# A change to a kernel

A Trainium2 kernel in raw Bass. Each change is traced through the code before it is run; then its result is given, and at the end why.

## The inputs

From the reference program:

~~~python
kernel_name = 'mk_vit_tower_postln_d1_tok_img768_r4_80e2cc'
~~~

The reference program's inputs, by name, type and shape:

~~~text
x: float32 [32, 3, 96, 96]
L0_tok_W: float32 [192, 768]
L0_tok_b: float32 [192]
L0_attn_qv_w: float32 [192, 384]
L0_attn_k_w: float32 [192, 192]
L0_attn_proj_w: float32 [192, 192]
L0_attn_proj_b: float32 [192]
L0_attn_ln_g: float32 [192]
L0_attn_ln_b: float32 [192]
L0_attn_fc1_w: float32 [192, 48]
L0_attn_fc1_b: float32 [48]
L0_attn_fc2_w: float32 [48, 24]
L0_attn_fc2_b: float32 [24]
L0_ffn_ln1_g: float32 [192]
L0_ffn_ln1_b: float32 [192]
L0_ffn_qkv_w: float32 [192, 576]
L0_ffn_qkv_b: float32 [576]
L0_ffn_proj_w: float32 [192, 192]
L0_ffn_proj_b: float32 [192]
L0_ffn_ln2_g: float32 [192]
L0_ffn_ln2_b: float32 [192]
L0_ffn_gate_w: float32 [192, 8]
L0_ffn_w1: float32 [8, 192, 768]
L0_ffn_b1: float32 [8, 768]
L0_ffn_w2: float32 [8, 768, 192]
L0_ffn_b2: float32 [8, 192]
~~~

## The kernel

This version passes the check below. Parts that the changes do not touch are left out, as marked.

~~~python
from contextlib import ExitStack
import concourse.bass as bass
from concourse import mybir
ALU = mybir.AluOpType
ACT = mybir.ActivationFunctionType
F32 = mybir.dt.float32
F16 = mybir.dt.float16
I32, U32 = mybir.dt.int32, mybir.dt.uint32
BF16 = mybir.dt.bfloat16
AX_X = mybir.AxisListType.X
B, N, C = 32, 36, 192
NREF = 10
BM = B - NREF
HEADS, HD = 12, 16
JB = 3
T = JB * N
NT = -(-B // JB)
NTOK = NT * T
MT = -(-BM // JB)
KF = 6
HF = C // 2
E1, E2 = C // 4, C // 8
STEPS = 3
EXP, HID = 8, 768
HJ = HID // 128
EPS = 1e-5
SCALE = float(HD) ** -0.5
COS_EPS = 1e-8
FIRST_REF = BM * N - (MT - 1) * T
LAST = B * N - (NT - 1) * T
CHUNKS = [(0, 4), (4, 4), (8, 3)]
P = 128
W = C + 2
CAP = -(-B * N // P) * P
NTILE = 2 * B * N // P + EXP - 1
RING, YB = 8, 3
WB = 3
PACK = 7
GROUPS = ((0, 2), (2, 5), (5, 8), (8, 11))
PAIR = 2 * HD
GB = C // PAIR
GR = GB // 2
OB = 3
ZEROS = [(z, min(NT, EXP * CAP // 96 - z)) for z in range(0, EXP * CAP // 96, NT)]
PIECES = 3 * EXP
NPACK = -(-NTILE // PACK)
HG, H3 = 4, 3
GW = H3 * HD
VW = JB * GW + JB
OG = 256
V_TOKB, V_APB, V_ALG, V_ALB = range(4)
G_DIFF, G_LN1, G_LN2 = range(3)
def vit_kernel(nc, d, out):
    with ExitStack() as ctx:
        def sb(name, shape, dt=F32):
            return ctx.enter_context(nc.sbuf_tensor(name, shape, dt))
        def sem(name):
            return ctx.enter_context(nc.semaphore(name))
        bank = [ctx.enter_context(nc.psum_tensor(f"bank{i}", [128, 512], F32)) for i in range(4)]
        wide = ctx.enter_context(nc.psum_tensor("wide", [128, 4, 512], F32))
        bank += [wide[:, r] for r in range(4)]
        xT = sb("xT", [128, NT, KF, T])
        tokw = sb("tokw", [128, KF, C])
        vecs_all = sb("vecs", [P, 4, C])
        vecs = vecs_all[0:T]
        gains = sb("gains", [HF, 3, 2, 2])
        fc1 = sb("fc1", [HF, 2, E1])
        fc1b = sb("fc1b", [E1, 1])
        fc2 = sb("fc2", [E1, E2])
        fc2b = sb("fc2b", [T, E2])
        kw = sb("kw", [HF, 2, C])
        wqv = sb("wqv", [P, 2, 2 * C])
        wq = sb("wq", [P, 2, C])
        wqT = sb("wqT", [HF, 2, C])
# ... lines 75 to 81 left out
        ident = sb("ident", [P, P])
        sel = sb("sel", [T, 2, T])
        pairm = sb("pairm", [P, PAIR])
        rowm = sb("rowm", [T, 4])
        bdm = sb("bdm", [HF, 2, HF])
# ... lines 87 to 90 left out
        hT_all = sb("hT", [P, 2, NTOK])
        hT = hT_all[0:HF]
        e1T_all = sb("e1T", [P, NTOK])
        e1T = e1T_all[0:E1]
        ex = sb("ex", [T, NT, E2])
        exs = sb("exs", [T, NT, E2])
        nrm = sb("nrm", [T, NT])
        rb = sb("rb", [T, E2])
        cosm = sb("cosm", [T, MT])
        th = sb("th", [T, MT])
        mask = sb("mask", [T, MT])
        mask2 = sb("mask2", [T, MT])
        gbd = sb("gbd", [HF, 2, HF])
        xs_all = sb("xs", [P, NT, C])
        xs = xs_all[0:T]
        xTs = sb("xTs", [P, 2, 2, T])
        spare = xT[:].rearrange("p t k n -> p (t k n)")
        qp = spare[0:T, 0:384].rearrange("p (b c) -> p b c", b=2)
        vm = spare[0:T, 384:1536].rearrange("p (b j c) -> p b j c", b=2, j=JB)
        qTb = spare[:, 1536:1968].rearrange("p (b u t) -> p b u t", b=2, u=2)
        osb = spare[0:T, 1968:1968 + OB * JB * C].rearrange("p (b j c) -> p b j c", b=OB, j=JB)
        oc = spare[0:T, 3696:4464].rearrange("p (b c) -> p b c", b=4)
        kref = spare[0:T, 2832:3600].rearrange("p (b c) -> p b c", b=4)
        stage = [spare[:, 4464:4464 + HJ * C], spare[:, 4464 + HJ * C:4464 + 2 * HJ * C]]
        stage += [hT_all[:].rearrange("p k n -> p (k n)")[:, b * HJ * C:(b + 1) * HJ * C] for b in range(2)]
        rm = sb("rm", [P, 2, 2, JB, PAIR])
# ... lines 117 to 121 left out
        nhalf = sb("nhalf", [P, 1])
# ... lines 123 to 141 left out
        row = sb("row", [T, NT, W + 1])
# ... lines 143 to 156 left out
        to = sb("to", [T, 2])
# ... lines 158 to 162 left out
        ones8 = sb("ones8", [P, EXP])
# ... lines 164 to 167 left out
        of = sb("of", [P, 3, NTILE])
# ... lines 169 to 181 left out
        xh, xl = sb("xh", [P, 2, 2, P], F16), sb("xl", [P, 2, 2, P], BF16)
        def slot_at(place, dt):
            return place[:, 0:HID].bitcast(dt).rearrange("p (k n) -> p k n", k=2)
        w1s = [(slot_at(tokw[:].rearrange("p k c -> p (k c)"), F16), slot_at(e1T_all[:], BF16)),
# ... lines 186 to 193 left out
        srt_dram = nc.dram_tensor("srt_dram", [EXP * CAP, W], F32, kind="Internal").ap()
        y_dram = nc.dram_tensor("y_dram", [2 * NTOK, C], F32, kind="Internal").ap()
        SCR = MT
        scratch = nc.dram_tensor("scratch", [SCR, JB * HEADS * N * HD], F32, kind="Internal").ap()
        tile_in = [sem(f"tile_in{t}") for t in range(NT)]
        tokw_in = sem("tokw_in")
        early_in = sem("early_in")
        attn_in = sem("attn_in")
        ffn_in = sem("ffn_in")
        w1_in = [sem(f"w1_in{b}") for b in range(WB)]
# ... lines 204 to 206 left out
        o_stored = [sem(f"o_stored{i}") for i in range(2)]
        oc_loaded = [sem(f"oc_loaded{i}") for i in range(4)]
        S = {}
        for name in ("tok_psum h_ready hT_psum hT_ready e1_psum e1_ready ex_psum sq_ready nrm_ready "
                     "exn_ready rb_psum cos_ready th_ready k_psum k_ready g_psum g_ready wqg_psum wqg_ready "
                     "xs_ready normed hm_ready xT_psum xT_ready qT_psum qv_psum qp_ready vm_ready qT_ready r_psum rm_ready o_psum "
                     "o_ready ocT_psum ocT_ready y_psum y_read var_ready std_ready pool_chain "
# ... lines 214 to 221 left out
        NI = STEPS * MT
        def moments_of(p):
            return p if p <= NI - 4 else 2 * p - (NI - 4)
        def first_of(t):
            return NI - 3 + 2 * t if t < 3 else NI + 3 + (t - 3 if t < 4 else 2 * t - 7)
        def second_of(t):
            return NI + 5 + 2 * t if t + 4 < NT else NI + NT + t
        def turn_of(q):
            return 3 + q
        def hid_turn(i, j):
            return i * (HJ // 2) + j // 2
        def hid_block(i, j):
            return bank[2 + hid_turn(i, j) % 4][:, (j % 2) * P:(j % 2 + 1) * P]
        def hid_pair(i, j):
            return bank[2 + hid_turn(i, j) % 4][:, 0:2 * P]
        def expert_of(engine, loaded, i):
            if i % PACK == 0:
                loaded[0] = engine.value_load(packs[0:1, i // PACK:i // PACK + 1], min_val=0, max_val=EXP ** PACK - 1)
            return (loaded[0] >> 3 * (i % PACK)) & EXP - 1
        def weights(q, low):
            e, k = q // 3, q % 3
            if k < 2:
                return (w1h, w1l)[low][:, e, k, :], stage[q % 4][:, 0:HID]
            return (w2h, w2l)[low][:, e].rearrange("p j c -> p (j c)"), stage[q % 4]
        EARLY = ["vecs", "fc1", "fc1b", "fc2", "fc2b", "ident", "sel", "rowm", "kw", "wqT", "bdm"]
        DIFF = ["wq", "wqv", "pairm", "wpa", "gains"]
        FFN = ["wqk", "wvo", "amask", "gate", "route", "rank"]
        tiles = dict(gains=gains, vecs=vecs, fc1=fc1, fc1b=fc1b, fc2=fc2, fc2b=fc2b, ident=ident, sel=sel, rowm=rowm,
                     kw=kw, wqT=wqT, bdm=bdm, wq=wq, wqv=wqv, pairm=pairm, wpa=wpa,
                     wqk=wqk, wvo=wvo, amask=amask, gate=gate, route=route, rank=rank)
        @block.sync
        def _(sp):
            sp.dma_start(tokw[:], d["tokw"]).then_inc(tokw_in, 16)
            for t in range(2):
                sp.dma_start(xT[:, t], d["xT"][t]).then_inc(tile_in[t], 16)
            for name in EARLY:
                sp.dma_start(tiles[name][:], d[name]).then_inc(early_in, 16)
            for t in range(2, NT):
                sp.dma_start(xT[:, t], d["xT"][t]).then_inc(tile_in[t], 16)
            for name in DIFF:
                sp.dma_start(tiles[name][:], d[name]).then_inc(attn_in, 16)
            for name in FFN:
                sp.dma_start(tiles[name][:], d[name]).then_inc(ffn_in, 16)
            sp.wait_ge(S["tok_psum"], NT)
            for i in range(NI + 1):
                if i < NI:
                    sp.wait_ge(S["o_ready"], i + 1)
# ... lines 269 to 278 left out
                for q in range(PIECES):
                    if (turn_of(q - 4) if q >= 4 else 0) != i:
                        continue
                    if q == 2:
                        sp.wait_ge(S["e1_psum"], len(CHUNKS))
                        sp.wait_ge(S["k_psum"], 4)
                    if q >= 4:
                        sp.wait_ge(S["low_ready"], q - 3)
# ... lines 287 to 293 left out
            def expert_weights(i):
                e = expert_of(sp, loaded, i)
                if i >= WB:
                    sp.wait_ge(S["hid_psum"], HJ // 2 * (i - WB + 1))
                for o, w in zip(w1s[i % WB], (w1h, w1l)):
                    sp.dma_start(o, w[:, bass.ds(e, 1)].rearrange("p a k n -> p (a k) n")).then_inc(w1_in[i % WB], 16)
            def sorted_rows(i):
                place = sp.value_load(row_i[0:1, i:i + 1], min_val=0, max_val=EXP * CAP - P)
                if i >= RING:
                    sp.wait_ge(S["srtT_psum"], i - RING + 1)
                    sp.wait_ge(S["ydst_ready"], i - RING + 1)
                sp.dma_start(xsrt[:, i % RING], srt_dram[bass.ds(place, P)]).then_inc(srt_in[i % RING], 16)
            loaded = [None]
            sp.wait_ge(S["exp_ready"], 1)
# ... lines 308 to 316 left out
            for b in range(YB):
                sp.wait_ge(y_stored[b], 16 * len(range(b, NTILE, YB)))
            for t in range(NT):
                n = T if t < NT - 1 else LAST
                sp.dma_start(yab[0:n, t].rearrange("p k c -> p (k c)"),
                             y_dram[2 * t * T:2 * (t * T + n)].rearrange("(p k) c -> p (k c)", k=2)).then_inc(tile_in[t], 16)
            out_tiles = out.rearrange("b n c -> (b n) c")
            for t in range(NT):
# ... lines 325 to 329 left out
        def _(pe):
            def mm(o, l, r, start=True, stop=True):
                return nc.tensor.matmul(o, l, r, start=start, stop=stop)
            def turn(o, i):
                for f in range(2):
                    last = nc.tensor.transpose(o[:, f, :], i[:, f * HF:(f + 1) * HF], ident[0:T, 0:T])
                return last
            def halves(b):
                return bank[b][0:HF, 0:2 * T].rearrange("p (f t) -> p f t", f=2)
            halves2 = bank[0][0:HF, 2 * T:4 * T].rearrange("p (f t) -> p f t", f=2)
            pe.wait_ge(tokw_in, 16)
            for t in range(NT + 1):
                if t == 1:
                    pe.wait_ge(early_in, 16 * len(EARLY))
                if t < NT:
                    pe.wait_ge(tile_in[t], 16)
                    if t >= 2:
                        pe.wait_ge(S["h_ready"], t - 1)
                    for k in range(KF):
                        last = mm(bank[t % 2][0:T, 0:C], xT[:, t, k, :], tokw[:, k, :], k == 0, k == KF - 1)
                    last.then_inc(S["tok_psum"], 1)
                if t >= 1:
                    pe.wait_ge(S["h_ready"], t)
                    if t >= 3:
                        pe.wait_ge(S["hT_ready"], t - 2)
                    turn(halves(2 + (t - 1) % 2), h[:, t - 1]).then_inc(S["hT_psum"], 1)
            for c, (t0, n) in enumerate(CHUNKS):
                pe.wait_ge(S["hT_ready"], t0 + n)
                for k in range(2):
                    last = mm(bank[4 + c][0:E1, 0:n * T], fc1[:, k, :], hT[:, k, t0 * T:(t0 + n) * T], k == 0, k == 1)
                last.then_inc(S["e1_psum"], 1)
            for i in range(4):
                t = MT - 1 + i
                for k in range(2):
                    last = mm(bank[i][0:T, 0:C], hT[:, k, t * T:(t + 1) * T], kw[:, k, :], k == 0, k == 1)
                last.then_inc(S["k_psum"], 1)
            pe.wait_ge(S["e1_ready"], len(CHUNKS))
            for t in range(NT):
                last = mm(bank[7][0:T, t * E2:(t + 1) * E2], e1T[:, t * T:(t + 1) * T], fc2[:])
            last.then_inc(S["ex_psum"], 1)
            pe.wait_ge(S["k_ready"], 4)
            for f in range(2):
                for i in range(4):
                    rows = T if i < 3 else LAST
                    a = kref[0:rows, i, f * HF:(f + 1) * HF]
                    last = mm(bank[2][0:HF, f * HF:(f + 1) * HF], a, a, i == 0, i == 3)
            last.then_inc(S["g_psum"], 1)
            pe.wait_ge(S["g_ready"], 1)
            for k in range(2):
                for f in range(2):
                    last = mm(bank[3][0:HF, k * C + f * HF:k * C + (f + 1) * HF],
                              wqT[:, f, k * HF:(k + 1) * HF], gbd[:, f, :])
            last.then_inc(S["wqg_psum"], 1)
            pe.wait_ge(S["exn_ready"], 1)
            for i in range(4):
                rows = T if i < 3 else LAST
                last = mm(bank[6][0:T, 0:E2], sel[0:rows, int(i > 0), :], ex[0:rows, MT - 1 + i, :], i == 0, i == 3)
            last.then_inc(S["rb_psum"], 1)
            def to_features(i):
                if i < MT:
                    pe.wait_ge(S["xs_ready"], i + 1)
                else:
                    pe.wait_ge(S["normed"], i - MT + 1)
                if i >= 1:
                    pe.wait_ge(S["xT_ready"], i)
                if i >= 7:
                    pe.wait_ge(S["ocT_ready"], i - 6)
                turn(halves(0), xs[:, i % MT]).then_inc(S["xT_psum"], 1)
            to_features(0)
            pe.wait_ge(attn_in, 16 * len(DIFF))
            pe.wait_ge(S["pad_ready"], 1)
            pe.wait_ge(S["wqg_ready"], 1)
            for i in range(NI + 5):
                q, p = i - 1, i - 5
                if p >= 0:
                    pe.wait_ge(oc_loaded[p % 4], 16 * (p // 4 + 1))
                    pe.wait_ge(S["xT_ready"], min(i + 1, NI))
                    if p >= 1:
                        pe.wait_ge(S["ocT_ready"], p)
                    turn(halves2, oc[:, p % 4]).then_inc(S["ocT_psum"], 1)
                if i + 1 < NI:
                    to_features(i + 1)
# ... lines 412 to 453 left out
            def to_columns(t):
                pe.wait_ge(S["x1_ready"], t + 1)
                turn(halves(0), x1[:, t % 2]).then_inc(S["x1T_psum"], 1)
            def logits(t):
                pe.wait_ge(S["xnT_ready"], t + 1)
                for k in range(2):
                    last = mm(bank[6][0:T, 160:160 + EXP], xnT[:, k, t * T:(t + 1) * T], gate[:, k, :], k == 0, k == 1)
                last.then_inc(S["lg_psum"], 1)
            def ranks(t):
                pe.wait_ge(S["chosen_ready"], t + 1)
                mm(bank[6][0:T, 176:176 + EXP], rank[:, 0, 0:T], chosen[:, t % 2])
                mm(bank[6][:, 192:192 + EXP], rank[:, 1, :], chosen[:, t % 2]).then_inc(S["rank_psum"], 1)
# ... lines 466 to 481 left out
                    def features(a):
                        for u in range(2):
                            for k in range(2):
                                last = mm(bank[1 + a][:, u * T:(u + 1) * T], wqk[:, a, k, u, :], x1T[:, i % 2, k, :], k == 0, k == 1)
                        return last
# ... lines 487 to 558 left out
            def srtT(b):
                return bank[b][0:HF, 0:2 * P].rearrange("p (k n) -> p k n", k=2)
            def columns_of(i):
                pe.wait_ge(srt_in[i % RING], 16 * (i // RING + 1))
                if i >= 2:
                    pe.wait_ge(S["srtT_ready"], i - 1)
                for f in range(2):
                    last = nc.tensor.transpose(srtT(i % 2)[:, f, :], xsrt[:, i % RING, f * HF:(f + 1) * HF], ident[:])
                last.then_inc(S["srtT_psum"], 1)
# ... lines 568 to 606 left out
            def start_sum(t):
                n = T if t < NT - 1 else LAST
                mm(bank[t % 8][0:n, 0:C], ident[0:n, 0:n], base[0:n, t], True, False)
# ... lines 610 to 617 left out
            for t in range(NT):
                n = T if t < NT - 1 else LAST
                pe.wait_ge(tile_in[t], 32)
                if t >= 8:
                    pe.wait_ge(S["out_ready"], t - 7)
# ... lines 623 to 627 left out
        def _(act):
            def copy(o, i):
                return nc.scalar.activation(o, i, ACT.Copy)
            def halves(b):
                return bank[b][0:HF, 0:2 * T].rearrange("p (f t) -> p f t", f=2)
            halves2 = bank[0][0:HF, 2 * T:4 * T].rearrange("p (f t) -> p f t", f=2)
            for t in range(NT):
                act.wait_ge(S["hT_psum"], t + 1)
                copy(hT[:, :, t * T:(t + 1) * T], halves(2 + t % 2)).then_inc(S["hT_ready"], 1)
            for c, (t0, n) in enumerate(CHUNKS):
                act.wait_ge(S["e1_psum"], c + 1)
                nc.scalar.activation(e1T[:, t0 * T:(t0 + n) * T], bank[4 + c][0:E1, 0:n * T], ACT.Gelu, bias=fc1b[:, 0:1]).then_inc(S["e1_ready"], 1)
            act.wait_ge(S["zeros_ready"], 1)
            blank = row[0:96].rearrange("p t w -> p (t w)")
            for z, n in ZEROS:
                nc.scalar.dma_start(srt_dram[z * 96:(z + n) * 96].rearrange("(p r) w -> p (r w)", p=96),
                                    blank[:, 0:n * W]).then_inc(S["zeroed"], 16)
            for i in range(4):
                act.wait_ge(S["k_psum"], i + 1)
                src = bank[i][0:T, 0:C]
                if i == 0:
                    nc.scalar.activation(kref[:, i, :], src, ACT.Copy, scale=rowm[:, 3:4]).then_inc(S["k_ready"], 1)
                else:
                    copy(kref[:, i, :], src).then_inc(S["k_ready"], 1)
            act.wait_ge(S["sq_ready"], 1)
            nc.scalar.activation(nrm[:], nrm[:], ACT.Sqrt).then_inc(S["nrm_ready"], 1)
            act.wait_ge(S["cos_ready"], 1)
            nc.scalar.activation(th[:], cosm[:], ACT.Tanh, scale=12.5).then_inc(S["th_ready"], 1)
            def affine(o, i, which):
                for f in range(2):
                    last = nc.scalar.activation(o[:, f], i[:, f], ACT.Identity, scale=gains[:, which, 0, f:f + 1], bias=gains[:, which, 1, f:f + 1])
                return last
            def from_turn(i):
                act.wait_ge(S["xT_psum"], i + 1)
                if i >= 2:
                    act.wait_ge(S["qv_psum"], i - 1)
                if i < MT:
                    last = copy(xTs[0:HF, i % 2], halves(0))
                else:
                    last = affine(xTs[0:HF, i % 2], halves(0), G_DIFF)
                last.then_inc(S["xT_ready"], 1)
            def normalise(p):
                n = moments_of(p)
                act.wait_ge(S["std_ready"], n + 1)
                act.wait_ge(S["xT_psum"], p + 1)
                nc.scalar.activation(xs[:, p % MT], yb[:, p % 2], ACT.Identity, scale=rstd[0:T, n % 4:n % 4 + 1],
                                     bias=shift[:, n % 4:n % 4 + 1]).then_inc(S["normed"], 1)
            from_turn(0)
            for i in range(NI + 6):
                q, p = i - 1, i - 5
                if 0 <= p < NI:
                    act.wait_ge(S["ocT_psum"], p + 1)
                    act.wait_ge(S["xT_psum"], min(i + 2, NI))
                    if p >= 1:
                        act.wait_ge(S["y_psum"], p)
                    copy(ocT[0:HF], halves2).then_inc(S["ocT_ready"], 1)
                if i + 1 < NI:
                    from_turn(i + 1)
                if i >= 6:
                    normalise(i - 6)
                if i < NT:
                    if i < MT:
                        act.wait_ge(S["xs_ready"], i + 1)
                    nc.scalar.activation(h[:, i], h[:, i], ACT.Copy, scale=mask2[:, i:i + 1] if i < MT else 2.0).then_inc(S["hm_ready"], 1)
                for w in (w for w in range(PIECES) if turn_of(w) == i):
                    act.wait_ge(piece_in[w % 4], 16 * (w // 4 + 1))
# ... lines 694 to 708 left out
            def columns(t):
                act.wait_ge(S["x1T_psum"], t + 1)
                if 0 <= t - 4 < NT:
                    act.wait_ge(S["xnT_psum"], t - 3)
                if t >= 2:
                    act.wait_ge(S["av_psum"], t - 1)
                affine(x1T[0:HF, t % 2], halves(0), G_LN1).then_inc(S["x1T_ready"], 1)
            def row_norm(o, x, r, b, n):
                return nc.scalar.activation(o, x, ACT.Identity, scale=r[0:T, n % 4:n % 4 + 1], bias=b[:, n % 4:n % 4 + 1])
# ... lines 718 to 766 left out
            def srtT_affine(i):
                act.wait_ge(S["srtT_psum"], i + 1)
                if i >= 2:
                    act.wait_ge(S["xl_ready"], i - 1)
                affine(x32[:, i % 2], bank[i % 2][0:HF, 0:2 * P].rearrange("p (k n) -> p k n", k=2), G_LN2).then_inc(S["srtT_ready"], 1)
# ... lines 772 to 788 left out
        def _(dve):
            V = nc.vector
# ... lines 791 to 793 left out
            def link(ins):
                chain[0] += 1
                ins.then_inc(S["dve_chain"], 1)
                dve.wait_ge(S["dve_chain"], chain[0])
            def vec(v):
                return vecs[:, v, :]
            def moments(x):
                b = n_ln[0] % 2
                if n_ln[0] >= 2:
                    dve.wait_ge(S["var_ready"], n_ln[0] - 1)
                if n_ln[0] >= 4:
                    dve.wait_ge(S["std_ready"], n_ln[0] - 3)
                link(V.bn_stats(stats[0:x.shape[0], b], x))
                n_ln[0] += 1
                V.bn_aggr(mv[0:x.shape[0], (n_ln[0] - 1) % 4], stats[0:x.shape[0], b]).then_inc(S["var_ready"], 1)
                return n_ln[0] - 1
            def centred(o, x, n, r=rstd):
                rows = x.shape[0]
                return V.tensor_scalar(o, x, mv[0:rows, n % 4, 0:1], r[0:rows, n % 4:n % 4 + 1], ALU.subtract, ALU.mult)
# ... lines 813 to 821 left out
            link(V.memset(ones8[:], 1.0))
            link(V.memset(ends[:, 0:1], 0.0))
            link(V.memset(ydst[:], 1 << 20))
            dve.wait_ge(early_in, 16 * len(EARLY))
            for t in range(NT):
                dve.wait_ge(S["tok_psum"], t + 1)
                V.tensor_tensor(h[:, t], bank[t % 2][0:T, 0:C], vec(V_TOKB), ALU.add).then_inc(S["h_ready"], 1)
            dve.wait_ge(S["ex_psum"], 1)
            link(V.tensor_tensor(ex[:], bank[7][0:T, 0:NT * E2].rearrange("p (t e) -> p t e", t=NT),
                                 fc2b[:, None, :].broadcast_to([T, NT, E2]), ALU.add))
            link(V.tensor_tensor(exs[:], ex[:], ex[:], ALU.mult))
            V.tensor_reduce(nrm[:], exs[:], AX_X, ALU.add).then_inc(S["sq_ready"], 1)
            dve.wait_ge(S["g_psum"], 1)
            V.tensor_tensor(gbd[:], bank[2][0:HF, 0:C].rearrange("p (f c) -> p f c", f=2),
                            bdm[:, 1:2, :].broadcast_to([HF, 2, HF]), ALU.mult).then_inc(S["g_ready"], 1)
            dve.wait_ge(S["wqg_psum"], 1)
            dve.wait_ge(attn_in, 16 * len(DIFF))
            V.tensor_copy(wqv[0:HF, :, 0:C], bank[3][0:HF, 0:2 * C].rearrange("p (k c) -> p k c", k=2)).then_inc(S["wqg_ready"], 1)
            dve.wait_ge(S["nrm_ready"], 1)
            link(V.tensor_scalar(nrm[:], nrm[:], COS_EPS, None, ALU.max))
            link(V.reciprocal(nrm[:], nrm[:]))
            V.tensor_tensor(ex[:], ex[:], nrm[:, :, None].broadcast_to([T, NT, E2]), ALU.mult).then_inc(S["exn_ready"], 1)
            dve.wait_ge(S["rb_psum"], 1)
            dve.wait_ge(S["exn_ready"], 1)
            link(V.tensor_copy(rb[:], bank[6][0:T, 0:E2]))
            link(V.tensor_tensor(exs[:, 0:MT], ex[:, 0:MT], rb[:, None, :].broadcast_to([T, MT, E2]), ALU.mult))
            V.tensor_reduce(cosm[:], exs[:, 0:MT], AX_X, ALU.add).then_inc(S["cos_ready"], 1)
            dve.wait_ge(S["th_ready"], 1)
            link(V.tensor_scalar(mask[:], th[:], 0.5, 0.5, ALU.mult, ALU.add))
            link(V.tensor_tensor(mask[:, MT - 1:MT], mask[:, MT - 1:MT], rowm[:, 0:1], ALU.mult))
            link(V.tensor_scalar(mask2[:], mask[:], -1.0, 2.0, ALU.mult, ALU.add))
            for t in range(MT):
                V.tensor_scalar(xs[:, t], h[:, t], mask[:, t:t + 1], None, ALU.mult).then_inc(S["xs_ready"], 1)
            def combine(t):
                dve.wait_ge(S["hm_ready"], t + 1)
                if t < MT:
                    link(V.scalar_tensor_tensor(out=xs[:, t], in0=xs[:, t], scalar=mask[:, t:t + 1], in1=h[:, t], op0=ALU.mult, op1=ALU.add))
                assert moments((xs if t < MT else h)[:, t]) == first_of(t)
            def normalise(t):
                dve.wait_ge(S["std_ready"], first_of(t) + 1)
                src = (xs if t < MT else h)[:, t]
                centred(x1[:, t % 2], src, first_of(t), rstd1).then_inc(S["x1_ready"], 1)
                centred(h1[:, t], src, first_of(t)).then_inc(S["h1_ready"], 1)
            for i in range(NI + 6):
                q, p = i - 1, i - 5
# ... lines 867 to 876 left out
                if 0 <= q < NI:
# ... lines 878 to 880 left out
                    V.tensor_tensor(rm[0:HF, q % 2], bank[3][0:HF, 0:2 * JB * PAIR].rearrange("p (u j c) -> p u j c", u=2, j=JB),
                                    pairm[0:HF, None, None, :].broadcast_to([HF, 2, JB, PAIR]), ALU.mult).then_inc(S["rm_ready"], 1)
                if 0 <= p < NI:
                    dve.wait_ge(S["y_psum"], p + 1)
# ... lines 885 to 919 left out
            def send_to(t):
                dve.wait_ge(S["rank_psum"], t + 1)
                link(V.tensor_tensor(pos[:], bank[6][0:T, 176:176 + EXP], taken[0:T], ALU.add))
                V.tensor_tensor(taken[:], taken[:], bank[6][:, 192:192 + EXP], ALU.add).then_inc(S["taken_ready"], 1)
                link(V.tensor_tensor(pick[:], mm8[:, t % 2], pos[:, None, :].broadcast_to([T, 2, EXP]), ALU.mult))
                link(V.tensor_reduce(to[:], pick[:], AX_X, ALU.add))
                if t == NT - 1:
                    link(V.tensor_scalar(to[:], to[:], beyond, None, ALU.add))
                V.tensor_copy(dst[:, t], to[:]).then_inc(S["dst_ready"], 1)
# ... lines 929 to 979 left out
            def looked_up(k, v):
                link(V.tensor_tensor(prod[:], own[:], v[:, None, :].broadcast_to([P, NTILE, EXP]), ALU.mult))
                link(V.tensor_reduce(of[:, k], prod[:], AX_X, ALU.add))
# ... lines 983 to 1000 left out
            def sorted_high(i):
                dve.wait_ge(S["srtT_ready"], i + 1)
                V.tensor_copy(xh[0:HF, i % 2], x32[:, i % 2]).then_inc(S["xh_ready"], 1)
            def split(i):
                for a in range(2):
                    cols = slice(a * 3 * P, (a + 1) * 3 * P)
                    o = slice(a * 3, (a + 1) * 3)
                    dve.wait_ge(S["hid_ready"], HJ // 2 * i + 2 + a)
                    if i >= 2 and a == 0:
                        dve.wait_ge(S["y_tile_psum"], i - 1)
                    high = hidh[:, i % 2, o].rearrange("p j n -> p (j n)")
                    V.tensor_copy(high, hidf[:, i % 2, cols]).then_inc(S["hidh_ready"], 1)
                    dve.wait_ge(S["hidh_ready"], 2 * i + a + 1)
                    V.tensor_tensor(hidl[:, i % 2, o].rearrange("p j n -> p (j n)"), hidf[:, i % 2, cols], high, ALU.subtract).then_inc(S["hidl_ready"], 1)
            def goes_to(i):
                link(V.scalar_tensor_tensor(out=goes[:, 0:1], in0=xsrt[:, i % RING, C + 1:C + 2], scalar=of[:, 0, i:i + 1], in1=xsrt[:, i % RING, C:C + 1],
                                            op0=ALU.not_equal, op1=ALU.add))
                V.copy_predicated(ydst[:, i:i + 1], valid[:, i:i + 1], goes[:, 0:1]).then_inc(S["ydst_ready"], 1)
# ... lines 1019 to 1041 left out
        def _(pool):
            G = nc.gpsimd
            chain, n_ln = [0], [0]
            def link(ins):
                chain[0] += 1
                ins.then_inc(S["pool_chain"], 1)
                pool.wait_ge(S["pool_chain"], chain[0])
            def root(twice=False, rows=T, offset=False, offset1=False):
                n = n_ln[0]
                k = slice(n % 4, n % 4 + 1)
                n_ln[0] += 1
                var = mv[0:rows, n % 4, 1:2]
                pool.wait_ge(S["var_ready"], n + 1)
                ve = veps[0:rows]
                link(G.tensor_scalar(ve, var, EPS, None, ALU.add))
                last = G.tensor_tensor(rstd[0:rows, k], ve, nhalf[0:rows], ALU.pow)
                if offset:
                    link(last)
                    last = G.tensor_scalar(shift[:, k], mv[0:rows, n % 4, 0:1], rstd[0:rows, k], -1.0, ALU.mult, ALU.mult)
                if twice:
                    link(last)
                    link(G.tensor_tensor(ve, var, rstd[0:rows, k], ALU.mult))
                    link(G.tensor_tensor(ve, ve, rstd[0:rows, k], ALU.mult))
                    link(G.tensor_scalar(ve, ve, EPS, None, ALU.add))
                    link(G.tensor_tensor(ve, ve, nhalf[0:rows], ALU.pow))
                    last = G.tensor_tensor(rstd1[:, k], ve, rstd[0:rows, k], ALU.mult)
                if offset1:
                    link(last)
                    last = G.tensor_scalar(shift1[:, k], mv[0:rows, n % 4, 0:1], rstd1[0:rows, k], -1.0, ALU.mult, ALU.mult)
                last.then_inc(S["std_ready"], 1)
                pool.wait_ge(S["std_ready"], n + 1)
            G.memset(row[:], 0.0).then_inc(S["zeros_ready"], 1)
            link(G.memset(nhalf[:], -0.5))
            for i in range(3, NI + 6):
                if 5 <= i < NI + 5:
                    root(offset=True)
                if NI + 1 <= i <= NI + 3:
                    root(twice=True, offset=True, offset1=True)
                for q in (q for q in range(PIECES) if turn_of(q) == i):
                    o, w = weights(q, 1)
                    pool.wait_ge(S["high_ready"], q + 1)
                    G.tensor_tensor(o, w, weights(q, 0)[0], ALU.subtract).then_inc(S["low_ready"], 1)
            def send(t):
                pool.wait_ge(S["dst_ready"], t + 1)
                for k in range(2):
                    G.indirect_dma_start(srt_dram, bass.IndirectOffsetOnAxis(dst[:, t, k:k + 1], 0), row[:, t, 0:W], None,
                                         bounds_check=EXP * CAP - 1, oob_is_err=False).then_inc(S["row_stored"], 16)
            for i in range(NT + 5):
                if i + 3 < NT:
                    if i >= 1:
                        pool.wait_ge(S["h1_ready"], i + 2)
                    root(twice=True, offset=True, offset1=True)
                if 1 <= i <= NT:
                    t = i - 1
                    if t >= 2:
                        pool.wait_ge(S["xn_ready"], t - 1)
                    root(offset=True)
                    pool.wait_ge(S["res_ready"], t + 1)
                    G.tensor_tensor(base[:, t], yb[:, t % 2], h1[:, t], ALU.add).then_inc(S["base_ready"], 1)
                if 0 <= i - 4 < NT:
                    send(i - 4)
            def sorted_low(i):
                pool.wait_ge(S["xh_ready"], i + 1)
                if i >= 2:
                    pool.wait_ge(S["hid_psum"], HJ // 2 * (i - 1))
                G.tensor_tensor(xl[0:HF, i % 2], x32[:, i % 2], xh[0:HF, i % 2], ALU.subtract).then_inc(S["xl_ready"], 1)
            sorted_low(0)
            pool.wait_ge(S["gates_ready"], 1)
            for i in range(NTILE + 1):
                if i + 1 < NTILE:
# ... lines 1112 to 1127 left out
def kernel(**inputs):
# ... lines 1129 to 1132 left out
    def halves(w):
        return w.reshape(2, HF, -1).transpose(1, 0, 2)
    def padded(w):
        return np.pad(halves(w), ((0, P - HF), (0, 0), (0, 0)))
# ... lines 1137 to 1139 left out
    place = np.arange(T) % N
    head = np.arange(HF) // HD
    same = (place[:, None] == place[None, :]) * np.float32(1.0 / NREF)
    sel = np.stack([same * (np.arange(T) >= FIRST_REF)[:, None], same], 1)
# ... lines 1144 to 1154 left out
    vec = [a["tok_b"], a["attn_proj_b"], a["attn_ln_g"], a["attn_ln_b"]]
    gains = [[a[ln + "_g"], a[ln + "_b"]] for ln in ("attn_ln", "ffn_ln1", "ffn_ln2")]
    route = np.zeros((P, 104), np.float32)
    route[:, 0:16] = np.tile(np.arange(EXP), 2)
# ... lines 1159 to 1190 left out
    for name, v in data.items():
        v = np.ascontiguousarray(v, dtype=np.float32)
        arrays["in_" + name] = v
        aps[name] = nc.dram_tensor("in_" + name, v.shape, F32, kind="ExternalInput").ap()
    out = nc.dram_tensor("out", (B, N, C), F32, kind="ExternalOutput").ap()
# ... lines 1196 to 1199 left out
~~~

## The check

Each version is built for the chip and then run in the instruction-level simulator with its race detector on. The run must end, and the outputs must be finite and agree with the reference within bounds. A version can fail by a data race, a semaphore race, a deadlock, NaN or inf, wrong values, a read of memory that it has not written, or a refusal by the build. The simulator fills memory that was never written with NaN and refuses most reads of bytes that still belong to an earlier tile.

## Change 1, to the kernel above

~~~diff
--- before.py
+++ after.py
@@ -28,7 +28,8 @@
 COS_EPS = 1e-8
 FIRST_REF = BM * N - (MT - 1) * T
 LAST = B * N - (NT - 1) * T
-CHUNKS = [(0, 4), (4, 4), (8, 3)]
+TILES = [*range(MT - 1, NT), *range(MT - 1)]
+NR = NT - MT + 1
 P = 128
 W = C + 2
 CAP = -(-B * N // P) * P
@@ -110,7 +111,7 @@
         qTb = spare[:, 1536:1968].rearrange("p (b u t) -> p b u t", b=2, u=2)
         osb = spare[0:T, 1968:1968 + OB * JB * C].rearrange("p (b j c) -> p b j c", b=OB, j=JB)
         oc = spare[0:T, 3696:4464].rearrange("p (b c) -> p b c", b=4)
-        kref = spare[0:T, 2832:3600].rearrange("p (b c) -> p b c", b=4)
+        kref = xs[:, MT - 1:]
         stage = [spare[:, 4464:4464 + HJ * C], spare[:, 4464 + HJ * C:4464 + 2 * HJ * C]]
         stage += [hT_all[:].rearrange("p k n -> p (k n)")[:, b * HJ * C:(b + 1) * HJ * C] for b in range(2)]
         rm = sb("rm", [P, 2, 2, JB, PAIR])
@@ -197,6 +198,7 @@
         scratch = nc.dram_tensor("scratch", [SCR, JB * HEADS * N * HD], F32, kind="Internal").ap()
         tile_in = [sem(f"tile_in{t}") for t in range(NT)]
         tokw_in = sem("tokw_in")
+        first_in = sem("first_in")
         early_in = sem("early_in")
         attn_in = sem("attn_in")
         ffn_in = sem("ffn_in")
@@ -207,7 +209,7 @@
         o_stored = [sem(f"o_stored{i}") for i in range(2)]
         oc_loaded = [sem(f"oc_loaded{i}") for i in range(4)]
         S = {}
-        for name in ("tok_psum h_ready hT_psum hT_ready e1_psum e1_ready ex_psum sq_ready nrm_ready "
+        for name in ("tok_psum h_ready hT_psum hT_ready e1_psum e1_ready exr_psum ex_psum sq_ready nrm_ready "
                      "exn_ready rb_psum cos_ready th_ready k_psum k_ready g_psum g_ready wqg_psum wqg_ready "
                      "xs_ready normed hm_ready xT_psum xT_ready qT_psum qv_psum qp_ready vm_ready qT_ready r_psum rm_ready o_psum "
                      "o_ready ocT_psum ocT_ready y_psum y_read var_ready std_ready pool_chain "
@@ -243,7 +245,8 @@
             if k < 2:
                 return (w1h, w1l)[low][:, e, k, :], stage[q % 4][:, 0:HID]
             return (w2h, w2l)[low][:, e].rearrange("p j c -> p (j c)"), stage[q % 4]
-        EARLY = ["vecs", "fc1", "fc1b", "fc2", "fc2b", "ident", "sel", "rowm", "kw", "wqT", "bdm"]
+        FIRST = ["vecs", "ident"]
+        EARLY = ["fc1", "fc1b", "fc2", "fc2b", "kw", "rowm", "sel", "bdm", "wqT"]
         DIFF = ["wq", "wqv", "pairm", "wpa", "gains"]
         FFN = ["wqk", "wvo", "amask", "gate", "route", "rank"]
         tiles = dict(gains=gains, vecs=vecs, fc1=fc1, fc1b=fc1b, fc2=fc2, fc2b=fc2b, ident=ident, sel=sel, rowm=rowm,
@@ -252,16 +255,23 @@
         @block.sync
         def _(sp):
             sp.dma_start(tokw[:], d["tokw"]).then_inc(tokw_in, 16)
-            for t in range(2):
-                sp.dma_start(xT[:, t], d["xT"][t]).then_inc(tile_in[t], 16)
-            for name in EARLY:
-                sp.dma_start(tiles[name][:], d[name]).then_inc(early_in, 16)
-            for t in range(2, NT):
+            for s, t in enumerate(TILES):
+                if s == 1:
+                    for name in FIRST:
+                        sp.dma_start(tiles[name][:], d[name]).then_inc(first_in, 16)
+                if s == 2:
+                    for name in EARLY:
+                        sp.dma_start(tiles[name][:], d[name]).then_inc(early_in, 16)
                 sp.dma_start(xT[:, t], d["xT"][t]).then_inc(tile_in[t], 16)
             for name in DIFF:
                 sp.dma_start(tiles[name][:], d[name]).then_inc(attn_in, 16)
             for name in FFN:
                 sp.dma_start(tiles[name][:], d[name]).then_inc(ffn_in, 16)
+            sp.wait_ge(S["zeros_ready"], 1)
+            blank = row[0:96].rearrange("p t w -> p (t w)")
+            for z, n in ZEROS:
+                sp.dma_start(srt_dram[z * 96:(z + n) * 96].rearrange("(p r) w -> p (r w)", p=96),
+                             blank[:, 0:n * W]).then_inc(S["zeroed"], 16)
             sp.wait_ge(S["tok_psum"], NT)
             for i in range(NI + 1):
                 if i < NI:
@@ -280,7 +290,7 @@
                     if (turn_of(q - 4) if q >= 4 else 0) != i:
                         continue
                     if q == 2:
-                        sp.wait_ge(S["e1_psum"], len(CHUNKS))
+                        sp.wait_ge(S["e1_psum"], NT)
                         sp.wait_ge(S["k_psum"], 4)
                     if q >= 4:
                         sp.wait_ge(S["low_ready"], q - 3)
@@ -338,53 +348,68 @@
                 return bank[b][0:HF, 0:2 * T].rearrange("p (f t) -> p f t", f=2)
             halves2 = bank[0][0:HF, 2 * T:4 * T].rearrange("p (f t) -> p f t", f=2)
             pe.wait_ge(tokw_in, 16)
-            for t in range(NT + 1):
-                if t == 1:
-                    pe.wait_ge(early_in, 16 * len(EARLY))
-                if t < NT:
+            for s in range(NT + 3):
+                if s < NT:
+                    t = TILES[s]
                     pe.wait_ge(tile_in[t], 16)
-                    if t >= 2:
-                        pe.wait_ge(S["h_ready"], t - 1)
+                    if s >= 1:
+                        pe.wait_ge(S["h_ready"], s)
                     for k in range(KF):
-                        last = mm(bank[t % 2][0:T, 0:C], xT[:, t, k, :], tokw[:, k, :], k == 0, k == KF - 1)
+                        last = mm(bank[0][0:T, 0:C], xT[:, t, k, :], tokw[:, k, :], k == 0, k == KF - 1)
                     last.then_inc(S["tok_psum"], 1)
-                if t >= 1:
-                    pe.wait_ge(S["h_ready"], t)
-                    if t >= 3:
-                        pe.wait_ge(S["hT_ready"], t - 2)
-                    turn(halves(2 + (t - 1) % 2), h[:, t - 1]).then_inc(S["hT_psum"], 1)
-            for c, (t0, n) in enumerate(CHUNKS):
-                pe.wait_ge(S["hT_ready"], t0 + n)
-                for k in range(2):
-                    last = mm(bank[4 + c][0:E1, 0:n * T], fc1[:, k, :], hT[:, k, t0 * T:(t0 + n) * T], k == 0, k == 1)
-                last.then_inc(S["e1_psum"], 1)
-            for i in range(4):
-                t = MT - 1 + i
-                for k in range(2):
-                    last = mm(bank[i][0:T, 0:C], hT[:, k, t * T:(t + 1) * T], kw[:, k, :], k == 0, k == 1)
-                last.then_inc(S["k_psum"], 1)
-            pe.wait_ge(S["e1_ready"], len(CHUNKS))
-            for t in range(NT):
-                last = mm(bank[7][0:T, t * E2:(t + 1) * E2], e1T[:, t * T:(t + 1) * T], fc2[:])
-            last.then_inc(S["ex_psum"], 1)
-            pe.wait_ge(S["k_ready"], 4)
-            for f in range(2):
-                for i in range(4):
-                    rows = T if i < 3 else LAST
-                    a = kref[0:rows, i, f * HF:(f + 1) * HF]
-                    last = mm(bank[2][0:HF, f * HF:(f + 1) * HF], a, a, i == 0, i == 3)
-            last.then_inc(S["g_psum"], 1)
-            pe.wait_ge(S["g_ready"], 1)
-            for k in range(2):
-                for f in range(2):
-                    last = mm(bank[3][0:HF, k * C + f * HF:k * C + (f + 1) * HF],
-                              wqT[:, f, k * HF:(k + 1) * HF], gbd[:, f, :])
-            last.then_inc(S["wqg_psum"], 1)
-            pe.wait_ge(S["exn_ready"], 1)
-            for i in range(4):
-                rows = T if i < 3 else LAST
-                last = mm(bank[6][0:T, 0:E2], sel[0:rows, int(i > 0), :], ex[0:rows, MT - 1 + i, :], i == 0, i == 3)
-            last.then_inc(S["rb_psum"], 1)
+                if 0 <= s - 2 < NT:
+                    t = TILES[s - 2]
+                    if s == 2:
+                        pe.wait_ge(early_in, 16 * len(EARLY))
+                    pe.wait_ge(S["hT_ready"], s - 1)
+                    if s >= 3:
+                        pe.wait_ge(S["e1_ready"], s - 2)
+                    for k in range(2):
+                        last = mm(bank[4][0:E1, 0:T], fc1[:, k, :], hT[:, k, t * T:(t + 1) * T], k == 0, k == 1)
+                    last.then_inc(S["e1_psum"], 1)
+                if 0 <= s - 1 < NT:
+                    if s == 1:
+                        pe.wait_ge(first_in, 16 * len(FIRST))
+                    pe.wait_ge(S["h_ready"], s)
+                    if s >= 2:
+                        pe.wait_ge(S["hT_ready"], s - 1)
+                    turn(halves(1), h[:, TILES[s - 1]]).then_inc(S["hT_psum"], 1)
+                if 0 <= s - 3 < NT:
+                    t = TILES[s - 3]
+                    pe.wait_ge(S["e1_ready"], s - 2)
+                    place = bank[5][0:T, (t - MT + 1) * E2:(t - MT + 2) * E2] if s - 3 < NR else bank[7][0:T, t * E2:(t + 1) * E2]
+                    last = mm(place, e1T[:, t * T:(t + 1) * T], fc2[:])
+                    if s - 3 == NR - 1:
+                        last.then_inc(S["exr_psum"], 1)
+                    if s - 3 == NT - 1:
+                        last.then_inc(S["ex_psum"], 1)
+                if 0 <= s - 4 < NR:
+                    i = s - 4
+                    if i >= 2:
+                        pe.wait_ge(S["k_ready"], i - 1)
+                    for k in range(2):
+                        last = mm(bank[2 + i % 2][0:T, 0:C], hT[:, k, TILES[i] * T:(TILES[i] + 1) * T], kw[:, k, :], k == 0, k == 1)
+                    last.then_inc(S["k_psum"], 1)
+                if s == 9:
+                    pe.wait_ge(S["k_ready"], NR)
+                    for f in range(2):
+                        for i in range(NR):
+                            rows = T if i < NR - 1 else LAST
+                            a = kref[0:rows, i, f * HF:(f + 1) * HF]
+                            last = mm(bank[6][0:HF, f * HF:(f + 1) * HF], a, a, i == 0, i == NR - 1)
+                    last.then_inc(S["g_psum"], 1)
+                    pe.wait_ge(S["exn_ready"], 1)
+                    for i in range(NR):
+                        rows = T if i < NR - 1 else LAST
+                        last = mm(bank[5][0:T, 128:128 + E2], sel[0:rows, int(i > 0), :], ex[0:rows, MT - 1 + i, :], i == 0, i == NR - 1)
+                    last.then_inc(S["rb_psum"], 1)
+                if s == 11:
+                    pe.wait_ge(S["g_ready"], 1)
+                    for k in range(2):
+                        for f in range(2):
+                            last = mm(bank[3][0:HF, k * C + f * HF:k * C + (f + 1) * HF],
+                                      wqT[:, f, k * HF:(k + 1) * HF], gbd[:, f, :])
+                    last.then_inc(S["wqg_psum"], 1)
             def to_features(i):
                 if i < MT:
                     pe.wait_ge(S["xs_ready"], i + 1)
@@ -631,26 +656,20 @@
             def halves(b):
                 return bank[b][0:HF, 0:2 * T].rearrange("p (f t) -> p f t", f=2)
             halves2 = bank[0][0:HF, 2 * T:4 * T].rearrange("p (f t) -> p f t", f=2)
-            for t in range(NT):
-                act.wait_ge(S["hT_psum"], t + 1)
-                copy(hT[:, :, t * T:(t + 1) * T], halves(2 + t % 2)).then_inc(S["hT_ready"], 1)
-            for c, (t0, n) in enumerate(CHUNKS):
-                act.wait_ge(S["e1_psum"], c + 1)
-                nc.scalar.activation(e1T[:, t0 * T:(t0 + n) * T], bank[4 + c][0:E1, 0:n * T], ACT.Gelu, bias=fc1b[:, 0:1]).then_inc(S["e1_ready"], 1)
-            act.wait_ge(S["zeros_ready"], 1)
-            blank = row[0:96].rearrange("p t w -> p (t w)")
-            for z, n in ZEROS:
-                nc.scalar.dma_start(srt_dram[z * 96:(z + n) * 96].rearrange("(p r) w -> p (r w)", p=96),
-                                    blank[:, 0:n * W]).then_inc(S["zeroed"], 16)
-            for i in range(4):
-                act.wait_ge(S["k_psum"], i + 1)
-                src = bank[i][0:T, 0:C]
-                if i == 0:
-                    nc.scalar.activation(kref[:, i, :], src, ACT.Copy, scale=rowm[:, 3:4]).then_inc(S["k_ready"], 1)
-                else:
-                    copy(kref[:, i, :], src).then_inc(S["k_ready"], 1)
-            act.wait_ge(S["sq_ready"], 1)
-            nc.scalar.activation(nrm[:], nrm[:], ACT.Sqrt).then_inc(S["nrm_ready"], 1)
+            for s in range(NT + 3):
+                if 0 <= s - 2 < NT:
+                    t = TILES[s - 2]
+                    act.wait_ge(S["e1_psum"], s - 1)
+                    nc.scalar.activation(e1T[:, t * T:(t + 1) * T], bank[4][0:E1, 0:T], ACT.Gelu, bias=fc1b[:, 0:1]).then_inc(S["e1_ready"], 1)
+                if 0 <= s - 1 < NT:
+                    t = TILES[s - 1]
+                    act.wait_ge(S["hT_psum"], s)
+                    copy(hT[:, :, t * T:(t + 1) * T], halves(1)).then_inc(S["hT_ready"], 1)
+                if 0 <= s - 4 < NR:
+                    i = s - 4
+                    act.wait_ge(S["k_psum"], i + 1)
+                    nc.scalar.activation(kref[:, i, :], bank[2 + i % 2][0:T, 0:C], ACT.Copy, scale=rowm[:, 3:4] if i == 0 else 1.0).then_inc(S["k_ready"], 1)
+            nc.scalar.activation(mask[:, 0:1], rowm[:, 0:1], ACT.Tanh)
             act.wait_ge(S["cos_ready"], 1)
             nc.scalar.activation(th[:], cosm[:], ACT.Tanh, scale=12.5).then_inc(S["th_ready"], 1)
             def affine(o, i, which):
@@ -822,30 +841,41 @@
             link(V.memset(ones8[:], 1.0))
             link(V.memset(ends[:, 0:1], 0.0))
             link(V.memset(ydst[:], 1 << 20))
-            dve.wait_ge(early_in, 16 * len(EARLY))
-            for t in range(NT):
-                dve.wait_ge(S["tok_psum"], t + 1)
-                V.tensor_tensor(h[:, t], bank[t % 2][0:T, 0:C], vec(V_TOKB), ALU.add).then_inc(S["h_ready"], 1)
-            dve.wait_ge(S["ex_psum"], 1)
-            link(V.tensor_tensor(ex[:], bank[7][0:T, 0:NT * E2].rearrange("p (t e) -> p t e", t=NT),
-                                 fc2b[:, None, :].broadcast_to([T, NT, E2]), ALU.add))
-            link(V.tensor_tensor(exs[:], ex[:], ex[:], ALU.mult))
-            V.tensor_reduce(nrm[:], exs[:], AX_X, ALU.add).then_inc(S["sq_ready"], 1)
-            dve.wait_ge(S["g_psum"], 1)
-            V.tensor_tensor(gbd[:], bank[2][0:HF, 0:C].rearrange("p (f c) -> p f c", f=2),
-                            bdm[:, 1:2, :].broadcast_to([HF, 2, HF]), ALU.mult).then_inc(S["g_ready"], 1)
+            dve.wait_ge(first_in, 16 * len(FIRST))
+            for s, t in enumerate(TILES):
+                dve.wait_ge(S["tok_psum"], s + 1)
+                V.tensor_tensor(h[:, t], bank[0][0:T, 0:C], vec(V_TOKB), ALU.add).then_inc(S["h_ready"], 1)
+                refs = slice(MT - 1, NT)
+                if s == 7:
+                    dve.wait_ge(S["exr_psum"], 1)
+                    dve.wait_ge(early_in, 16 * len(EARLY))
+                    link(V.tensor_tensor(ex[:, refs], bank[5][0:T, 0:NR * E2].rearrange("p (t e) -> p t e", t=NR),
+                                         fc2b[:, None, :].broadcast_to([T, NR, E2]), ALU.add))
+                    link(V.tensor_tensor(exs[:, refs], ex[:, refs], ex[:, refs], ALU.mult))
+                    V.tensor_reduce(nrm[:, refs], exs[:, refs], AX_X, ALU.add).then_inc(S["sq_ready"], 1)
+                if s == 8:
+                    dve.wait_ge(S["nrm_ready"], 1)
+                    V.tensor_tensor(ex[:, refs], ex[:, refs], nrm[:, refs, None].broadcast_to([T, NR, E2]), ALU.mult).then_inc(S["exn_ready"], 1)
+                if s == 10:
+                    dve.wait_ge(S["g_psum"], 1)
+                    V.tensor_tensor(gbd[:], bank[6][0:HF, 0:C].rearrange("p (f c) -> p f c", f=2),
+                                    bdm[:, 1:2, :].broadcast_to([HF, 2, HF]), ALU.mult).then_inc(S["g_ready"], 1)
+                    dve.wait_ge(S["rb_psum"], 1)
+                    link(V.tensor_copy(rb[:], bank[5][0:T, 128:128 + E2]))
             dve.wait_ge(S["wqg_psum"], 1)
             dve.wait_ge(attn_in, 16 * len(DIFF))
             V.tensor_copy(wqv[0:HF, :, 0:C], bank[3][0:HF, 0:2 * C].rearrange("p (k c) -> p k c", k=2)).then_inc(S["wqg_ready"], 1)
-            dve.wait_ge(S["nrm_ready"], 1)
-            link(V.tensor_scalar(nrm[:], nrm[:], COS_EPS, None, ALU.max))
-            link(V.reciprocal(nrm[:], nrm[:]))
-            V.tensor_tensor(ex[:], ex[:], nrm[:, :, None].broadcast_to([T, NT, E2]), ALU.mult).then_inc(S["exn_ready"], 1)
-            dve.wait_ge(S["rb_psum"], 1)
-            dve.wait_ge(S["exn_ready"], 1)
-            link(V.tensor_copy(rb[:], bank[6][0:T, 0:E2]))
+            own_t = MT - 1
+            dve.wait_ge(S["ex_psum"], 1)
+            link(V.tensor_tensor(ex[:, 0:own_t], bank[7][0:T, 0:own_t * E2].rearrange("p (t e) -> p t e", t=own_t),
+                                 fc2b[:, None, :].broadcast_to([T, own_t, E2]), ALU.add))
+            link(V.tensor_tensor(exs[:, 0:own_t], ex[:, 0:own_t], ex[:, 0:own_t], ALU.mult))
+            V.tensor_reduce(nrm[:, 0:own_t], exs[:, 0:own_t], AX_X, ALU.add).then_inc(S["sq_ready"], 1)
+            dve.wait_ge(S["sq_ready"], 2)
             link(V.tensor_tensor(exs[:, 0:MT], ex[:, 0:MT], rb[:, None, :].broadcast_to([T, MT, E2]), ALU.mult))
-            V.tensor_reduce(cosm[:], exs[:, 0:MT], AX_X, ALU.add).then_inc(S["cos_ready"], 1)
+            link(V.tensor_reduce(cosm[:], exs[:, 0:MT], AX_X, ALU.add))
+            dve.wait_ge(S["nrm_ready"], 2)
+            V.tensor_tensor(cosm[:, 0:own_t], cosm[:, 0:own_t], nrm[:, 0:own_t], ALU.mult).then_inc(S["cos_ready"], 1)
             dve.wait_ge(S["th_ready"], 1)
             link(V.tensor_scalar(mask[:], th[:], 0.5, 0.5, ALU.mult, ALU.add))
             link(V.tensor_tensor(mask[:, MT - 1:MT], mask[:, MT - 1:MT], rowm[:, 0:1], ALU.mult))
@@ -1072,6 +1102,10 @@
                 pool.wait_ge(S["std_ready"], n + 1)
             G.memset(row[:], 0.0).then_inc(S["zeros_ready"], 1)
             link(G.memset(nhalf[:], -0.5))
+            for n, span in enumerate((slice(MT - 1, NT), slice(0, MT - 1))):
+                pool.wait_ge(S["sq_ready"], n + 1)
+                link(G.tensor_scalar(nrm[:, span], nrm[:, span], COS_EPS ** 2, None, ALU.max))
+                G.tensor_tensor(nrm[:, span], nrm[:, span], nhalf[0:T].broadcast_to([T, span.stop - span.start]), ALU.pow).then_inc(S["nrm_ready"], 1)
             for i in range(3, NI + 6):
                 if 5 <= i < NI + 5:
                     root(offset=True)
~~~

### Trace

1. Hunks in order.
- Constants: `CHUNKS` goes; `TILES` = [7,8,9,10,0..6] and `NR` = 11-8+1 = 4 arrive.
- `kref` moves from `spare` columns 2832..3600 to `xs[:, 7:]`, which is slots 7..10.
- New semaphores `first_in`, `exr_psum`.
- `EARLY` is split into `FIRST` (2 names) and `EARLY` (9 names).
- Sync: loads follow `TILES`, and the `ZEROS` DMAs move here from Scalar. The stage 2 wait becomes `e1_psum >= NT`.
- PE: one software pipeline with s = 0..13 over banks 0 (tok), 1 (hT), 4 (e1), 5 (reference ex, then rb), 7 (own ex), 2/3 (k), 6 (gram), 3 (wqg).
- Scalar: a matching pipeline, the Sqrt removed, a dummy Tanh into `mask[:, 0:1]`.
- Vector: normalisation split into references and own tiles, with the own norm applied to `cosm`.
- Pool: `nrm` becomes max(nrm, 1e-16) ** -0.5 in two spans.

2. Input loads. 2 + 9 = 11 names, the same set as before. `tokw_in` and `tile_in[7]` gate the first matmul. `ident` is first used by the transpose at s=1, behind `first_in >= 32`. `vecs` is first used by Vector behind the same full count. `fc1`, `fc2`, `kw`, `sel` and `wqT` are used by PE only after `early_in >= 144` at s=2. `fc2b` and `bdm` are read by Vector from s=7, after its own `early_in` wait. Scalar reads `fc1b` and `rowm` after `e1_psum >= 1`, which PE can signal only after that `early_in` wait. All names are covered.

3. PE and Scalar, first trips.
- PE s=0: tok into bank 0, `tok_psum`=1.
- s=1: waits `h_ready >= 1`, tok, then a transpose into bank 1, `hT_psum`=1. Scalar s=1 gives `hT_ready`=1.
- PE s=2: `h_ready >= 2`, tok 3, `hT_ready >= 1`, e1 into bank 4, `e1_psum`=1, transpose 2. Scalar s=2: Gelu, `e1_ready`=1, then copy, `hT_ready`=2.
- PE s=3: e1 needs `hT_ready >= 2` and `e1_ready >= 1`, both from Scalar s=2. fc2 reads `e1T` of tile 7 behind `e1_ready >= 1`.

Scalar trip s consumes only what PE trip s produces, in PE's order e1, transpose, k. No circular wait appears here.

4. Middle and end. At s=4, k0 goes to bank 2; s=5, k1 to bank 3; s=6, k2 to bank 2 after `k_ready >= 1`; s=7, k3 to bank 3 after `k_ready >= 2`. Tile 10's fc2 is s=6 and raises `exr_psum`. The last e1 is s=12 (`hT_ready >= 11`), and the last fc2 is s=13 (`e1_ready >= 11`), raising `ex_psum`. `range(NT + 3)` ends at 13, so nothing is dropped.

5. Could s=9 deadlock? PE waits `k_ready >= 4` (Scalar s=7, fed by PE s=7) and `exn_ready >= 1`. Vector s=8 needs `tok_psum >= 9`, from PE s=8, and `nrm_ready >= 1`. Pool gives that after two memsets and `sq_ready >= 1`, which Vector raises at s=7 from `exr_psum`, from PE s=6. Before s=9, PE needs at most `h_ready >= 9`, issued by Vector before its s=8 norm wait. Vector s=10 waits `g_psum` and `rb_psum`, both from PE s=9. PE s=11 waits `h_ready >= 11` and `g_ready`, both Vector s=10 before anything depending on s=11. The chain terminates.

6. Bank sharing. The Trainium skill's PSUM page makes two engines in one bank and quadrant at once an error, columns notwithstanding.
- Bank 0: each tok waits for `h_ready >= s`, so Vector has finished reading.
- Bank 1: transpose waits `hT_ready >= s-1`.
- Bank 4: `e1_ready >= s-2`.
- Bank 5: Vector reads after `exr_psum`; PE returns at s=9 only after `exn_ready`, which follows the linked read. Vector reads columns 128..151 after `rb_psum`, and PE writes nothing there in s=10..13, because fc2 then targets bank 7.
- Bank 7: read only after `ex_psum`, the last write.
- Bank 6: gram read after `g_psum`; `g_ready` waited at s=11.
- Bank 3: wqg at s=11 follows `k_ready >= 4`.

At the exit, `to_features(0)` waits `xs_ready >= 1`, later than every Vector PSUM read in the prologue. Banks are closed.

7. Accumulation flags. Gram runs f=0 with four matmuls to completion, then f=1; the tok, e1 and k groups are each contiguous in their bank. A later start clears the bits of finished columns but not their data, so ex columns 0..95 survive. No open group is interleaved.

8. `kref` over `xs` slots. Scalar fills slots 7..10 and PE reads them for gram. Vector's first printed `xs` write, including slot 7, comes after `g_psum >= 1` at s=10. Slots 8..10 have no other printed writer in the prologue. `stage` 2 and 3 overwrite `hT`: its readers are e1 and k only, and Sync waits for 11 and 4. `spare` is reused after all eleven toks. The alias lines left out are not judged.

9. Same-engine hazards on Vector. The skill's VectorE page says the flush does not make a read-after-write safe. Slot 7 of `ex` is scaled at s=8 with `exn_ready`, and the old `dve.wait_ge(S["exn_ready"], 1)` is gone. Is the later `exs` product reading it unordered? PE waits `exn_ready` before rb, and Vector waits `rb_psum >= 1`, so it is ordered through PE. Likewise `h[:, 6]`, written at s=10, is seen through PE's `h_ready >= 11` followed by `wqg_psum`. `exs` is rewritten after `sq_ready >= 2`; the `cosm` reduce is linked before the in-place product.

10. Pool norm. `nhalf` is linked before use; the max is linked before pow; spans 7..10 and 0..6 match the two `sq_ready` counts. Operands are SBUF, and the pow form is already used in `root`, here with a free-dimension broadcast. 1e-16 is representable in fp32, and (max(s, 1e-16))^-0.5 equals 1/max(sqrt(s), 1e-8).

11. Values. `rb` uses normalised reference `ex`. `cosm[:, 7]` uses normalised slot 7, while slots 0..6 use raw `ex` and are multiplied by `nrm[:, 0:7]` after `nrm_ready >= 2`. The factor leaves the sum, so the cosine is unchanged. Each PSUM place maps back to its tile: t-7 in bank 5, t in bank 7.

12. Dummy Tanh writes `mask[:, 0:1]`. Vector overwrites all of `mask` after `th_ready`, raised by a later Scalar instruction on the strict FIFO queue the skill describes. `rowm` has landed. The stray value is replaced.

13. Zeroing. 9216/96 = 96 rows per partition, in 9 DMAs, the last with n=8. Each still adds 16 to `zeroed`, after `zeros_ready`, which Pool raises unconditionally. The waits on `zeroed` are left out, but the total is unchanged.

14. No fault follows from the printed lines. The riskiest new access is the read of `ex[:, 7]` without its former wait, closed by `dve.wait_ge(S["rb_psum"], 1)`. Next is `kref` in `xs`, closed by the `g_psum` wait. The remaining doubt is in left-out aliases of `xs_all` and `row`. The forecast is a pass.

Verdict before the run: it passes the check (chance of passing: 87 in 100).

### Result

The version passed the check. It also gave the right result on a Trainium2 chip.

## Why change 1 passed

A near version failed with a data race:

~~~text
RaceCondition: Single-core race (core 0)
WRITE(xT) without proper synchronization with prior op WRITE(xT) that updates tile_in4 to 16, but this WRITE only waited on tile_in4 >= 0. The prior op is SDMA packets on HWDGE queue of SP (qSPDynamicHW) engines 0,1,2,3,4,5,6,7,8,9,10,11,12,13,14,15 (#20 on engine 0).
Prior Instruction I-72 :  SP DMACopy out=[dt.float32@xT_set+2592:[[7128, 128], [1, 648]]] in=[dt.float32@in_xT_set+331776:[[648, 128], [1, 648]]] queue=qSPDynamicHW mode=Copy oob_is_err=True cce_op=AluOpType.bypass single_packet=False ant_dge_precooked=True  update:S[tile_in4]+=16
[cut]
~~~

From that version to this one:

~~~diff
--- before.py
+++ after.py
@@ -112,5 +112,5 @@
         osb = spare[0:T, 1968:1968 + OB * JB * C].rearrange("p (b j c) -> p b j c", b=OB, j=JB)
         oc = spare[0:T, 3696:4464].rearrange("p (b c) -> p b c", b=4)
-        kref = spare[0:T, 2832:3600].rearrange("p (b c) -> p b c", b=4)
+        kref = xs[:, MT - 1:]
         stage = [spare[:, 4464:4464 + HJ * C], spare[:, 4464 + HJ * C:4464 + 2 * HJ * C]]
         stage += [hT_all[:].rearrange("p k n -> p (k n)")[:, b * HJ * C:(b + 1) * HJ * C] for b in range(2)]
@@ -670,5 +670,5 @@
                     act.wait_ge(S["k_psum"], i + 1)
                     nc.scalar.activation(kref[:, i, :], bank[2 + i % 2][0:T, 0:C], ACT.Copy, scale=rowm[:, 3:4] if i == 0 else 1.0).then_inc(S["k_ready"], 1)
-            nc.scalar.activation(th[:, 0:1], ones8[0:T, 0:1], ACT.Tanh)
+            nc.scalar.activation(mask[:, 0:1], rowm[:, 0:1], ACT.Tanh)
             act.wait_ge(S["cos_ready"], 1)
             nc.scalar.activation(th[:], cosm[:], ACT.Tanh, scale=12.5).then_inc(S["th_ready"], 1)
~~~

The pass depends most on where `kref` lives now that the reference path starts early. Each `xT` tile takes 6*108 = 648 columns, so tile 4 is 2592..3240 and tile 5 is 3240..3888. The old `kref` at 2832..3600 lay over both. In `TILES`, tiles 4 and 5 come at positions 8 and 9, while Scalar writes `kref` at s=4..7. At that point nothing on Scalar's path has waited for `tile_in[4]` or `tile_in[5]`, and PE has not yet read those tiles.

The near version's message says this: a write to `xT` "only waited on tile_in4 >= 0" against the DMA at offset 2592. The second write's instruction is cut off; it is likely the first `kref` activation, slot 0 at 2832..3024, inside tile 4. The message states the rule: the write needs synchronization with the earlier one.

The kernel before the change kept the same `kref` place, but its k matmuls came after all eleven token matmuls in PE order, each behind its `tile_in`, and Scalar waited for `k_psum`.

`kref = xs[:, MT - 1:]` uses slots 7..10. Vector's own writes reach only slots 0..7, and they follow `dve.wait_ge(S["g_psum"], 1)`, raised after gram has read `kref`. Spelling out the other changed line, the dummy Tanh, is not needed for a message about `xT`.

The trace in hindsight. The forecast was right. Step 8 decided it: it places `kref` in slots 7..10, names the writers and closes slot 7 with `g_psum`. It also says spare is reused only after the eleven toks, but does not say that the old place overlapped tiles 4 and 5 still being loaded, which is why the move is needed. Step 14 ranked the `ex[:, 7]` read above it; that read is ordered by `rb_psum`. 

Recounted: 32 and 144 for the input waits, nine zeroing DMAs with a last n of 8, trips to s=13. Steps 8 and 14 left the hidden aliases open, and step 13 the hidden waits on `zeroed`; the pass settles both for the simulator, and the separate chip result was right. Step 12 leaned on Scalar's strict FIFO for completion order, which the page states for the queue only; no race was reported.

To carry over. When a change reorders input loads and starts a stage earlier, compare each scratch alias over an input buffer, in columns, with the tiles not yet loaded or read at the stage's first write.
